# A change to a kernel

A Trainium2 kernel in raw Bass. Each change is traced through the code before it is run; then its result is given, and at the end why.

## The inputs

From the reference program:

~~~python
kernel_name = 'mk_sandwich_d1_jaxref_r4_f09347'
_drawn_inputs = setup_inputs
def setup_inputs(seed: int=0):
    np.random.seed(seed)
    _w = jnp.asarray
    def _L0_attn_setup():
        import jax, jax.numpy as jnp
        import numpy as np
        B, L, D, H = (4, 1024, 512, 16)
        HD = D // H
        EPS = 1e-09
        def phi(x):
            return jax.nn.elu(x) + 1.0
        key = jax.random.key(seed)
        k1, k2, k3 = jax.random.split(key, 3)
        x = jax.random.normal(k1, (B, L, D), dtype=jnp.float32)
        W_qkv = jax.random.normal(k2, (3 * D, D), dtype=jnp.float32) * D ** (-0.5)
        W_out = jax.random.normal(k3, (D, D), dtype=jnp.float32) * D ** (-0.5)
        return {'x': x, 'W_qkv': W_qkv, 'W_out': W_out}
    _L0_attn_in = _L0_attn_setup()
    def _L0_ffn_setup():
        import jax, jax.numpy as jnp
        import numpy as np
        GROUP_SIZE = 64
        def ternary_quant(w_fp32, g=GROUP_SIZE):
            w = w_fp32.astype(jnp.bfloat16)
            w_g = w.reshape(-1, g)
            scale = jnp.clip(jnp.mean(jnp.abs(w_g), axis=-1, keepdims=True), 1e-08, None)
            q = jnp.clip(jnp.round(w_g / scale), -1, 1)
            w_hat = (q * scale).reshape(w.shape)
            return w + jax.lax.stop_gradient(w_hat - w)
        def rms_norm(x):
            eps = jnp.finfo(x.dtype).eps.astype(jnp.float32)
            xf = x.astype(jnp.float32)
            inv = jax.lax.rsqrt(jnp.mean(xf * xf, axis=-1, keepdims=True) + eps)
            return (xf * inv).astype(x.dtype)
        key = jax.random.key(seed)
        k1, k2, k3 = jax.random.split(key, 3)
        B, S, D = (2, 512, 512)
        H = 4 * D
        x = jax.random.normal(k1, (B, S, D), dtype=jnp.float32).astype(jnp.bfloat16)
        w_gate_up = jax.random.normal(k2, (2 * H, D), dtype=jnp.float32) * 0.02
        w_proj = jax.random.normal(k3, (D, H), dtype=jnp.float32) * 0.02
        return {'x': x, 'w_gate_up': w_gate_up, 'w_proj': w_proj}
    _L0_ffn_in = _L0_ffn_setup()
    _d = {'L0_attn_x': _L0_attn_in['x'], 'L0_attn_W_qkv': _L0_attn_in['W_qkv'], 'L0_attn_W_out': _L0_attn_in['W_out'], 'L0_ffn_w_gate_up': _L0_ffn_in['w_gate_up'], 'L0_ffn_w_proj': _L0_ffn_in['w_proj']}
    _x0 = _d['L0_attn_x']
    _d['L0_attn_x'] = jax.random.normal(jax.random.fold_in(jax.random.key(seed), 1), (4, 1024, 512), dtype=_x0.dtype)
    del _x0
    return _d
def setup_inputs(seed=0):
    import zlib
    import numpy as np
    out = dict(_drawn_inputs(seed))
    spreads = {}
    factors = {}
    for name, (base, spread) in spreads.items():
        noise = np.random.default_rng([zlib.crc32(name.encode()), seed]).standard_normal(out[name].shape)
        drawn = base * np.exp(spread * noise) if base else spread * noise
        out[name] = jnp.asarray(drawn.astype(out[name].dtype))
    for name, factor in factors.items():
        out[name] = (out[name] * factor).astype(out[name].dtype)
    return out
~~~

## The kernel

This version passes the check below. Parts that the changes do not touch are left out, as marked.

~~~python
from contextlib import ExitStack
import concourse.bass as bass
from concourse import mybir
F32 = mybir.dt.float32
F32R = mybir.dt.float32r
BF16 = mybir.dt.bfloat16
FP16 = mybir.dt.float16
ALU = mybir.AluOpType
ACT = mybir.ActivationFunctionType
AX_X = mybir.AxisListType.X
P = 128
EPS_LN = 1e-5
# ... lines 13 to 21 left out
def sandwich_kernel(nc, x_in, w_qkv, w_out, w_gu, w_proj, out):
    B, L, D = x_in.shape
# ... lines 24 to 39 left out
    with ctx:
# ... lines 41 to 88 left out
        x1_b = sb("x1_b", [P, NT, D], F32, at_sets + 4 * NT * D)
# ... lines 90 to 139 left out
        TURNED = {0: [2], 1: [3], 2: [4], 3: [5]}
        for m in range(4, MT):
            n = TURNED[m - 1][-1] + 1
            TURNED[m] = [n, n + 1] if m % 2 == 0 else [n]
        assert TURNED[MT - 1] == [NBATCH - 1]
        QW = 2 * N
        QG = QW // GROUP
        RAW = 3
        PARTS = 1
        RING = 6
        raw_q = sb("raw_q", [P, RAW, N], F32)
# ... lines 151 to 160 left out
        raw_q_in = [sem(f"raw_q_in{i}") for i in range(RAW)]
# ... lines 162 to 252 left out
                else:
                    yield r, bank, wout_hi, wout_lo, slice((r - NG) * P, (r - NG + 1) * P)
        def half_source(b, i):
            kind, n = BATCHES[b]
            if kind == "gu":
                return w_gu[i * FF + n * P:i * FF + (n + 1) * P, :]
            return w_proj.rearrange("(r p) k -> p r k", p=P)[:, :, (2 * n + i) * P:(2 * n + i + 1) * P]
        def half_place(b, i):
            kind, n = BATCHES[b]
            if kind == "gu":
                return wgu_t[:, :, i * FF + n * P:i * FF + (n + 1) * P]
            return wproj_t[:, 2 * n + i].rearrange("p (r e) -> p r e", e=P)
        def own_instruction(eng):
            eng.sem_inc(passed_pool if eng is nc.gpsimd else passed_dve, 1)
        class Step:
            def __init__(self, which):
                self.odd = which % 2 == 1
                self.att = which < NC
                self.next = which < NC - 1
                self.early = which == NC - 1
                self.last = which == NC
                self.single = E_OUT if self.early else MT
        def run_steps(eng, step):
            for s in range(3, NC + 1):
                step(s, Step(s))
        block = ctx.enter_context(nc.Block())
        @block.sync
        def _(sp):
            def load_raw(i):
                if i < KD:
                    rows = w_qkv.rearrange("(s j p) k -> p j s k", s=3, p=P)[:, i]
                else:
                    rows = w_out.rearrange("(t p) k -> p t k", p=P)
                sp.dma_start(raw_a[i][:], rows).then_inc(raw_a_in[i], 16)
            def load_halves(first, last):
                for n in range(first, last):
                    if n >= RAW:
                        sp.wait_ge(q_wb, n - RAW + 1)
                    src = half_source(n // 2, n % 2)
                    dst = raw_q[:, n % RAW]
                    if len(src.shape) == 3:
                        dst = dst.rearrange("p (r e) -> p r e", e=P)
                    sp.dma_start(dst, src).then_inc(raw_q_in[n % RAW], 16)
            for t in range(NT):
                sp.dma_start(xn[:, t], x_ch[0][:, t]).then_inc(x0_in[t], 16)
            for i in range(KD + 1):
                load_raw(i)
            load_halves(0, RAW)
            sp.wait_ge(t1_done, KD)
            sp.dma_start(xn[:], x_ch[1]).then_inc(x_loaded, 16)
            sp.dma_start(x1[:], x_ch[0]).then_inc(xres_loaded, 16)
            load_halves(RAW, 20)
            sp.wait_ge(att_hi, 2 * KD)
            sp.wait_ge(att_lo, 2 * KD)
            sp.dma_start(x1_b[:], x_ch[1]).then_inc(xres_loaded, 16)
            load_halves(20, 30)
            sp.wait_ge(x1_ready, 2 * NT)
            sp.dma_start(out_ch[1], x1_b[:]).then_inc(kept_x1, 16)
            load_halves(30, 34)
            sp.wait_ge(t3_done, 2 * KD)
            sp.dma_start(xn[:], x_ch[2]).then_inc(x_loaded, 16)
            load_halves(34, 2 * NBATCH)
            sp.wait_ge(y_ready, NT)
            sp.wait_ge(kept_x1, 16)
            sp.dma_start(x1[:], out_ch[1]).then_inc(back_x1, 16)
            sp.dma_start(out_ch[0], xn[:]).then_inc(stored, 16)
            sp.wait_ge(stored, 16)
            sp.dma_start(xn[:], x_ch[3]).then_inc(x_loaded, 16)
            def finish(s, do):
                if do.last:
                    for t in range(NT):
                        sp.wait_ge(y_ready, at(NT, s - 1, t))
                        sp.dma_start(out_ch[s - 1][:, t], x1[:, t]).then_inc(stored, 16)
                    return
                sp.wait_ge(y_ready, NT * s)
                if do.att and not do.early:
                    sp.dma_start(x1[:], x_ch[s]).then_inc(xres_loaded, 16)
                sp.dma_start(out_ch[s - 1], xn[:]).then_inc(stored, 16)
            def step(s, do):
                if do.next:
                    sp.wait_ge(t3_done, KD * s)
                    sp.dma_start(xn[:], x_ch[s + 1]).then_inc(x_loaded, 16)
                if do.early:
                    sp.wait_ge(att_hi, KD * (s + 1))
                    sp.wait_ge(att_lo, KD * (s + 1))
                    sp.dma_start(x1_last[:], x_ch[s]).then_inc(xres_loaded, 16)
                finish(s, do)
            sp.wait_ge(back_x1, 16)
            finish(2, Step(2))
            run_steps(sp, step)
            sp.wait_ge(stored, 16 * (NC - 1 + NT))
        @block.tensor
        def _(pe):
            def transpose_raw(first, last):
                for r, bank, _, _, _ in weight_tiles(first, last):
                    i, n = divmod(r, 3) if r < NG else (KD, r - NG)
                    if n == 0:
                        pe.wait_ge(raw_a_in[i], 16)
                    if r >= 8:
                        pe.wait_ge(wa_hi, r - 3)
                        pe.wait_ge(wa_lo, r - 3)
                    elif r >= 4:
                        pe.wait_ge(xt_hi, r - 3)
                        pe.wait_ge(xt_lo, r - 3)
                    for k in range(KD):
                        done = pe.transpose(bank[:, k * P:(k + 1) * P], raw_a[i][:, n, k * P:(k + 1) * P], ident_f[:])
                    done.then_inc(wa_t, 1)
# ... lines 360 to 592 left out
            def feed_forward_of_both():
# ... lines 594 to 598 left out
                for m in range(BEHIND):
                    first, last = TURNED[m][0], TURNED[m][-1]
# ... lines 601 to 614 left out
                for m in range(BEHIND, MT):
                    first, last = TURNED[m][0], TURNED[m][-1]
# ... lines 617 to 692 left out
        def _(act):
# ... lines 694 to 697 left out
            def cast(b):
                wb = PLACES[b][0]
                if b >= RING:
                    act.wait_ge(q_t, 2 * (b - RING + 1))
                elif b < 4:
                    act.wait_ge(qkv_done, NG)
                else:
                    act.wait_ge(out_done, NT)
                for i in range(2):
                    n = 2 * b + i
                    act.wait_ge(raw_q_in[n % RAW], 16 * (n // RAW + 1))
                    act.activation(wb[:, i * N:(i + 1) * N], raw_q[:, n % RAW], ACT.Copy).then_inc(q_wb, 1)
            def put_half(b, i):
                act.wait_ge(q_t, 2 * b + i + 1)
                src = ps[3][:].rearrange("p (k n) -> p k n", n=P)
                kind, n = BATCHES[b]
                if kind == "gu":
                    act.activation(half_place(b, i), src, ACT.Copy).then_inc(q_out, 1)
                else:
                    if n == 0 and i == 0:
                        act.wait_ge(qkv_done, 2 * NG)
                    act.wait_ge(q_grow, n + 1)
                    act.activation(half_place(b, i), src, ACT.Copy,
                                   scale=grow[:, 2 * n + i:2 * n + i + 1]).then_inc(q_out, 1)
            def turn(b):
                kind, m = BATCHES[b]
                if kind == "gu":
                    act.wait_ge(q_shrink, m // 2 + 1)
                    if m >= 2:
                        act.wait_ge(q_t, 2 * (GU_AT[m - 2] + 1))
                    act.activation(diag[:, m % 2], unit_b[:], ACT.Copy, scale=shrink[:, m:m + 1]).then_inc(q_diag, 1)
            def turn_and_cast(b):
                if b + 2 < NBATCH:
                    turn(b + 2)
                if b + RING < NBATCH:
                    cast(b + RING)
# ... lines 734 to 751 left out
            def out_hi(s, j):
                act.wait_ge(att_out, at(KD, s, j))
                if s == 2:
                    act.wait_ge(FF_SECOND["pr_done"], j + 1)
                if j == 0 and s == 3:
                    act.wait_ge(FF_SECOND["pr_done"], MT)
                if j == 0 and s > 3:
                    act.wait_ge(out_done, NT * s)
                act.activation(outt_of(s, 0)[:, j], sets_of(s)[2][:, j % 2], ACT.Copy).then_inc(att_hi, 1)
            def x3_hi(f, tiles=range(KD), first_bank=0, x=x3t):
                for i, k in enumerate(tiles):
                    act.wait_ge(t3_done, at(KD, f, k))
                    act.activation(x[:, 0, k], ps[first_bank + i][:], ACT.Copy).then_inc(x3t_hi, 1)
            def hidden_gate(s, m, single=MT):
                f = s - 1
                q, c = ffn(f)
                act.wait_ge(q["gate_done"], at(MT, c, m))
                if m < 2:
                    act.wait_ge(q["acc_done"], (MT - 1) * c)
                elif m == 2:
                    act.wait_ge(q["sq_done"], at(MT, c, 0))
                else:
                    act.wait_ge(q["acc_done"], (MT - 1) * c + m - 2)
                if f == 1 and m == 0:
                    act.wait_ge(out_done, 2 * NT)
                act.activation(ht_of(f)[:, m % 2], pair_bank(f, m, 0, single)[:], ACT.Silu,
                               scale=1.0 / SCALE3).then_inc(q["silu_done"], 1)
            def hidden_hi(s, m):
                f = s - 1
                q, c = ffn(f)
                act.wait_ge(q["h_done"], at(MT, c, m))
                if f == 1:
                    if m == 0:
                        act.wait_ge(att_lo, 2 * KD)
                    if m == MT // 4:
                        act.wait_ge(kept_x1, 16)
                    if m == MT // 2:
                        act.wait_ge(FF_MAIN["pr_done"], EARLY)
                    if m == MT // 2 + EARLY:
                        act.wait_ge(ss_done, 1)
                    if m == 3 * MT // 4:
                        act.wait_ge(q_t, 2 * NBATCH)
                else:
                    if f == 0 and m == 0:
                        act.wait_ge(out_done, NT)
                    if f == 0 and m == EARLY:
                        act.wait_ge(out_done, 2 * NT)
                    if m == 0:
                        act.wait_ge(q["pr_done"], MT * c)
                    if m >= (HR + EARLY if f == 0 else HR):
                        act.wait_ge(q["pr_done"], at(MT, c, m - HR))
                act.activation(hid_of(f, 0, m), ht_of(f)[:, m % 2], ACT.Copy).then_inc(q["h_hi"], 1)
            def hidden_square(s, m):
                f = s - 1
                q, c = ffn(f)
                h = ht_of(f)[:, m % 2]
                act.wait_ge(q["h_lo"], at(MT, c, m))
                if m == 0 and f > 1:
                    act.wait_ge(ss_done, f)
                act.activation(acc_of(f)[:] if m == 0 else h, h, ACT.Square, scale=grow[:, m:m + 1]).then_inc(q["sq_done"], 1)
            def hidden(s, m, single=MT):
                hidden_gate(s, m, single)
                hidden_hi(s, m)
                hidden_square(s, m)
            def close(s, do):
                if do.next:
                    act.wait_ge(qkv_done, NG * (s + 1))
                    for k in range(KD):
                        act.wait_ge(t1_done, at(KD, s + 1, k))
                        act.activation(xnt[:, 0, k], ps[k][:], ACT.Copy).then_inc(xt_hi, 1)
            def step(s, do):
                if do.att:
                    features(s, 0), features(s, 1), out_hi(s, 0), features(s, 2)
                    x3_hi(s - 1)
                    out_hi(s, 1), features(s, 3)
                for m in range(MT):
                    hidden(s, m, do.single)
                    if do.early and E_OUT <= m < E_OUT + NT:
                        t = m - E_OUT
                        act.wait_ge(out_done, at(NT, s, t))
                        act.activation(o_last[:, t], ps[2 + t % 2][:], ACT.Copy).then_inc(o_kept, 1)
                    if do.early and m in (E_T3, E_T3 + 1):
                        k = 2 * (m - E_T3)
                        x3_hi(s, (k, k + 1), 2, x3t_last)
                    if m in (3, 5) and do.att:
                        out_hi(s, 1 + m // 2)
                close(s, do)
            def start():
                split_weights(0, 4)
                split_x(0)
                split_weights(4, 4 * KD)
                features(0, 0, True), features(0, 1, True), split_x(1)
                out_hi(0, 0), features(0, 2, True), out_hi(0, 1), features(0, 3, True)
                cast(0), cast(1), out_hi(0, 2), features(1, 0, True)
# ... lines 846 to 853 stand in the diff
                        put_half(b, 0)
                        if n == 0:
                            hidden_hi(1, m)
                        put_half(b, 1)
                        if m > 2:
                            turn_and_cast(b)
                        else:
                            cast(b + RING)
                    hidden_square(1, m)
                    if m == 1:
                        out_hi(1, 3)
                    if m == 2:
                        turn(5), turn(6)
                x3_hi(1, first_bank=4, x=x3t_b)
                for m in range(BEHIND, MT):
                    first, last, n = TURNED[m][0], TURNED[m][-1], m - BEHIND
                    hidden_gate(1, m), put_half(first, 0)
                    if n > 0:
                        hidden_square(2, n - 1)
                    hidden_hi(1, m)
                    if last > first:
                        put_half(first, 1)
                    hidden_gate(2, n), put_half(last, int(last == first)), hidden_square(1, m), hidden_hi(2, n)
                    if last > first:
                        put_half(last, 1)
                    for b in TURNED[m]:
                        turn_and_cast(b)
                for i in range(BEHIND):
                    n = MT - BEHIND + i
                    hidden_gate(2, n), hidden_square(2, n - 1)
                    if i < KD:
                        split_x(2, (i,), lambda k: ps[3])
                    hidden_hi(2, n)
                hidden_square(2, MT - 1)
                features(2, 0, True), features(2, 1, True), out_hi(2, 0), features(2, 2, True)
                out_hi(2, 1), features(2, 3, True), out_hi(2, 2), out_hi(2, 3)
                act.wait_ge(qkv_done, 3 * NG)
                split_x(3, bank=lambda k: ps[4 + k])
            start()
            run_steps(act, step)
        @block.gpsimd
        def _(pool):
            for n, (t, v) in enumerate(((ident_f, 0.0), (ident_b, 0.0), (unit_b, 0.0), (ones, 1.0), (mhalf, -0.5), (grs, GROUP * 1e-8))):
                pool.memset(t[:], v).then_inc(setup_done, 1)
            pool.wait_ge(setup_done, 6)
            for t, v in ((ident_f, 1.0), (ident_b, 1.0), (unit_b, UNIT)):
                pool.affine_select(out=t[:], in_=t[:], compare_op=ALU.not_equal, fill=v, base=0,
                                   pattern=[[-1, P]], channel_multiplier=1).then_inc(setup_done, 1)
            def part(a, i):
                return a[:, i * QW // PARTS:(i + 1) * QW // PARTS].rearrange("p (g e) -> p g e", e=GROUP)
            def spread(a, i):
                groups = a[:, i * QG // PARTS:(i + 1) * QG // PARTS]
                return groups.unsqueeze(2).to_broadcast([P, QG // PARTS, GROUP])
            def divide(b):
                wb, yq = PLACES[b]
                pool.wait_ge(q_rec, b + 1)
                for i in range(PARTS):
                    pool.tensor_tensor(part(yq, i), part(wb, i), spread(grs[:, b % RING, :, 0], i), ALU.mult).then_inc(q_y, 1)
            def row_power(i):
                pair = slice(2 * i, 2 * i + 2)
                bound, power, rest = row_bound[:, pair], grow[:, pair], shrink[:, pair]
                pool.wait_ge(q_bound, i + 1)
                pool.tensor_scalar(power, bound, LEADING_BIT, None, ALU.mult).then_inc(q_power, 1)
                pool.wait_ge(q_power, 2 * i + 1)
# ... lines 918 to 920 left out
            def scale_back(b):
                yq = PLACES[b][1]
                pool.wait_ge(q_tern, b + 1)
                for i in range(PARTS):
                    pool.tensor_tensor(part(yq, i), part(yq, i), spread(gsc[:, b % RING], i), ALU.mult).then_inc(q_wh, 1)
# ... lines 926 to 949 left out
            def scale_back_and_divide(b):
                if b + 2 < NBATCH:
                    scale_back(b + 2)
                if b + 4 < NBATCH:
                    power_and_divide(b + 4)
            def power_and_divide(b):
                divide(b)
                if BATCHES[b][0] == "gu" and BATCHES[b][1] % 2 == 1:
                    row_power(BATCHES[b][1] // 2)
# ... lines 959 to 966 left out
            def norm_x1(s, x1=x1, early=False):
                f = s - 1
                rstd("3", f)
                if early:
                    pool.wait_ge(t3_done, KD * f)
                elif f < 2:
                    pool.wait_ge(t1_done, KD * 2)
                    if f == 1:
                        pool.wait_ge(t3_done, KD)
                else:
                    pool.wait_ge(t1_done, KD * (s + 1))
                    pool.wait_ge(stored, 16 * f)
                own_instruction(pool)
                for t in range(NT):
                    pool.tensor_scalar(xn[:, t], x1[:, t], LN["3"]["rstd"][:, t:t + 1], LN["3"]["nb"][:, t:t + 1],
                                       ALU.mult, ALU.add).then_inc(xn3_ready, 1)
            def add_square(f, m):
                q, c = ffn(f)
                acc = acc_of(f)
                if m >= 1:
                    pool.wait_ge(q["sq_done"], at(MT, c, m))
                    if m > 1:
                        pool.wait_ge(q["acc_done"], (MT - 1) * c + m - 1)
                    pool.tensor_tensor(acc[:], acc[:], ht_of(f)[:, m % 2], ALU.add).then_inc(q["acc_done"], 1)
            def close(s, do):
                f = s - 1
                if s > 1:
                    rstd("f", f)
                x1_of = x1_last if do.last else x1
                y = x1 if do.last else xn
                if do.next:
                    pool.wait_ge(t1_done, KD * (s + 2))
                if s == 1:
                    pool.wait_ge(t1_done, 3 * KD)
                if do.early:
                    pool.wait_ge(t3_done, KD * (s + 1))
                if do.last:
                    pool.wait_ge(y_ready, NT * f)
                for t in range(NT):
                    pool.wait_ge(fin_x, at(NT, f, t))
                    own_instruction(pool)
                    pool.tensor_scalar(y[:, t], x1_of[:, t], 1.0, LN["f"]["nb"][:, t:t + 1], ALU.mult, ALU.add).then_inc(y_ready, 1)
            def step(s, do):
                if do.att:
                    finish_x1(s - 1), numden(s, 0), norm_x1(s), numden(s, 1), numden(s, 2), numden(s, 3)
                for m in range(MT):
                    add_square(s - 1, m)
                    if m == 9 and do.next:
                        norm_x(s + 1)
                    if do.early and m == E_ADD:
                        finish_x1(s, x1_last)
                    if do.early and m == E_NORM:
                        norm_x1(s + 1, x1=x1_last, early=True)
                close(s, do)
            def start():
                norm_x(0), numden(0, 0), norm_x(1), numden(0, 1), numden(0, 2), numden(0, 3)
                numden(1, 0), divide(0), scale_back(0), numden(1, 1), rstd("2", 0), divide(1), row_power(0)
                finish_x1_rows(0), norm_x1(1), scale_back(1), divide(2)
                numden(1, 2), scale_back(2), divide(3), row_power(1)
                scale_back(3), divide(4), numden(1, 3)
# ... lines 1027 to 1041 stand in the diff
                    if TURNED[m][-1] > b:
                        scale_back_and_divide(b + 1)
                    if n > 0:
                        add_square(1, n - 1)
                    if m == MT - 1:
                        norm_x(2)
                for m in range(MT - BEHIND, MT):
                    add_square(1, m - 1)
                    if m == MT - BEHIND + 1:
                        rstd("f", 0)
                add_square(1, MT - 1)
                close(1, Step(1))
                numden(2, 0), numden(2, 1), norm_x(3), numden(2, 2), numden(2, 3)
                close(2, Step(2))
            start()
            run_steps(pool, step)
        @block.vector
        def _(dve):
            def split_weights(first, last):
                for r, bank, hi, lo, cols in weight_tiles(first, last):
                    dve.wait_ge(wa_hi, r + 1)
                    dve.tensor_tensor(lo[:, :, cols], bank[:].rearrange("p (k n) -> p k n", k=KD),
                                      hi[:].bitcast(F32)[:, :, cols], ALU.subtract).then_inc(wa_lo, 1)
            def scale(b):
                if b < NBATCH:
                    scale_sums(b), scale_rest(b)
            def scale_sums(b):
                if b < NBATCH:
                    dve.wait_ge(q_wb, 2 * (b + 1))
                    dve.tensor_reduce(grs[:, b % RING, :, 0], PLACES[b][0][:].rearrange("p (g e) -> p g e", e=GROUP), AX_X, ALU.add,
                                      apply_absolute_value=True).then_inc(q_sum, 1)
            def scale_rest(b):
                if b >= NBATCH:
                    return
                scales = gsc[:, b % RING]
                dve.wait_ge(q_sum, b + 1)
                dve.tensor_reduce(scales, grs[:, b % RING], AX_X, ALU.max).then_inc(q_scale, 1)
                dve.wait_ge(q_scale, b + 1)
                dve.reciprocal(grs[:, b % RING, :, 0], scales).then_inc(q_rec, 1)
                kind, m = BATCHES[b]
                if kind == "gu":
                    dve.tensor_reduce(row_max[:, m], scales.rearrange("p (h g) -> p h g", h=2), AX_X, ALU.max).then_inc(q_max, 1)
                    if m % 2 == 1:
                        dve.wait_ge(q_max, m + 1)
                        dve.tensor_reduce(row_bound[:, m - 1:m + 1], row_max[:, m - 1:m + 1], AX_X, ALU.mult).then_inc(q_bound, 1)
            def row_shrink(i):
                pair = slice(2 * i, 2 * i + 2)
                dve.wait_ge(q_grow, i + 1)
                dve.reciprocal(shrink[:, pair], grow[:, pair]).then_inc(q_shrink, 1)
            def shrink_turned(b):
                if b < NBATCH and BATCHES[b][0] == "gu" and BATCHES[b][1] % 2 == 1:
                    row_shrink(BATCHES[b][1] // 2)
            def ternary(b):
                if b >= NBATCH:
                    return
                y = PLACES[b][1][:]
                dve.wait_ge(q_y, PARTS * (b + 1))
                dve.tensor_scalar(y, y, 1.0 / GROUP, -1.0 / GROUP, ALU.min, ALU.max).then_inc(q_clip, 1)
                dve.wait_ge(q_clip, b + 1)
                dve.tensor_scalar(y, y, ROUND, ROUND, ALU.add, ALU.subtract).then_inc(q_tern, 1)
            def diff(b):
                if b >= NBATCH:
                    return
                wb, yq = PLACES[b]
                dve.wait_ge(q_wh, PARTS * (b + 1))
                dve.tensor_tensor(yq[:], yq[:], wb[:], ALU.subtract).then_inc(q_diff, 1)
            def stats(which, c, src, wait):
# ... lines 1109 to 1121 left out
                else:
                    eps = EPS_LN * (D // HEADS) if which == "2" else EPS_LN
                    scale = SCALE3 ** -2 if which == "3" else 1.0
                    dve.tensor_scalar(q["var"][:], q["mv"][:, :, 1], eps, scale, ALU.add, ALU.mult).then_inc(q["var_s"], 1)
# ... lines 1126 to 1132 left out
            def front(s, j, odd, start=False):
                front_features(s, j)
                front_products(s, j, start)
                front_sums(s, j, odd)
            def front_features(s, j):
                tq, tk, tr, ts = sets_of(s)
                d = j % 2
                dve.wait_ge(phi_act, at(2 * KD, s, 2 * j))
                dve.scalar_tensor_tensor(tq[:, d], tq[:, d], 1.0, tr[:, d], ALU.min, ALU.add).then_inc(phiq, 1)
                dve.wait_ge(phi_act, at(2 * KD, s, 2 * j + 1))
                dve.scalar_tensor_tensor(tk[:, d], tk[:, d], 1.0, ts[:, d], ALU.min, ALU.add).then_inc(phik, 1)
            def front_products(s, j, start=False):
                tq, tk, tr, ts = sets_of(s)
                d = j % 2
                dve.wait_ge(qkv_done, at(NG, s, 3 * j + 2))
                dve.wait_ge(phiq, at(KD, s, j))
                dve.wait_ge(phik, at(KD, s, j))
                dve.tensor_tensor(tr[:, d], tk[:, d], qkv_bank(start, 3 * j + 2)[:], ALU.mult).then_inc(kv_done, 1)
            def front_sums(s, j, odd):
                tq, tk, tr, ts = sets_of(s)
                d = j % 2
                if odd:
                    dve.wait_ge(carry_done, 2 * KD * s)
                one = ones[:, 0:1].to_broadcast([P, N])
                dve.wait_ge(phik, at(KD, s, j))
                dve.tensor_tensor_scan(ts[:, d], one, tk[:, d], carry[:, 1, j:j + 1] if odd else 0.0,
                                       ALU.mult, ALU.add).then_inc(kc_done, 1)
                dve.wait_ge(kv_done, at(KD, s, j))
                dve.tensor_tensor_scan(tr[:, d], one, tr[:, d], carry[:, 0, j:j + 1] if odd else 0.0,
                                       ALU.mult, ALU.add).then_inc(kvc_done, 1)
                dve.wait_ge(kc_done, at(KD, s, j))
                dve.tensor_copy(carry[:, 1, j:j + 1], ts[:, d, N - 1:N]).then_inc(carry_done, 1)
                dve.wait_ge(kvc_done, at(KD, s, j))
                dve.tensor_copy(carry[:, 0, j:j + 1], tr[:, d, N - 1:N]).then_inc(carry_done, 1)
            def back_reciprocal(s, j):
                tq, tk, tr, ts = sets_of(s)
                d = j % 2
                dve.wait_ge(den_ready, at(KD, s, j))
                dve.reciprocal(tk[:, d], tk[:, d]).then_inc(rec_done, 1)
            def back_output(s, j):
                tq, tk, tr, ts = sets_of(s)
                d = j % 2
                dve.wait_ge(num_ready, at(KD, s, j))
                dve.wait_ge(rec_done, at(KD, s, j))
                dve.wait_ge(carry_done, 2 * KD * s + 2 * (j + 1))
                dve.tensor_tensor(tr[:, d], tq[:, d], tk[:, d], ALU.mult).then_inc(att_out, 1)
            def back_lo(s, j):
                tq, tk, tr, ts = sets_of(s)
                d = j % 2
                dve.wait_ge(att_hi, at(KD, s, j))
                if s == 2:
                    dve.wait_ge(FF_SECOND["pr_done"], KD + j + 1)
                dve.tensor_tensor(outt_of(s, 1)[:, j], tr[:, d], outt_of(s, 0).bitcast(F32)[:, j], ALU.subtract).then_inc(att_lo, 1)
            def back_split(s, j):
                back_output(s, j)
                back_lo(s, j)
# ... lines 1189 to 1196 left out
            def stats_x1(f, x1=x1):
                stats("3", f, lambda t: x1[:, t], lambda t: dve.wait_ge(x1_ready, at(NT, f, t)))
# ... lines 1199 to 1202 left out
            def hidden(f, m, single=MT):
                hidden_value(f, m, single)
                hidden_lo(f, m)
            def hidden_value(f, m, single=MT):
                q, c = ffn(f)
                h = ht_of(f)[:, m % 2]
                dve.wait_ge(q["silu_done"], at(MT, c, m))
                dve.wait_ge(q["up_done"], at(MT, c, m))
                dve.tensor_tensor(h, h, pair_bank(f, m, 1, single)[:], ALU.mult).then_inc(q["h_done"], 1)
            def hidden_lo(f, m):
                q, c = ffn(f)
                dve.wait_ge(q["h_hi"], at(MT, c, m))
                dve.tensor_tensor(hid_of(f, 1, m), ht_of(f)[:, m % 2], hid_of(f, 0, m), ALU.subtract).then_inc(q["h_lo"], 1)
# ... lines 1216 to 1241 left out
                stats("f", f, lambda t: ps[4 + t][:], before_tile)
                add_final(f, x1_last if do.last else x1)
                if do.att and not do.early:
                    stats_att(s)
            def step(s, do):
                f = s - 1
                if do.att:
                    front_features(s, 0), add_ln2(f), front_products(s, 0), front_sums(s, 0, do.odd)
                    stats_x1(f), back_reciprocal(s, 0), back_split(s, 0)
                    front(s, 1, do.odd), back_reciprocal(s, 1)
                    x3_lo(f), back_split(s, 1), front(s, 2, do.odd)
                    hidden_value(f, 0, do.single), front_features(s, 3), hidden_lo(f, 0), front_products(s, 3)
                    hidden_value(f, 1, do.single), front_sums(s, 3, do.odd), hidden_lo(f, 1)
                for m in range(MT):
                    if not do.att or m >= 2:
                        hidden(f, m, do.single)
                    if do.early and m == E_STATS2:
                        stats("2", s, lambda t: o_last[:, t], lambda t: dve.wait_ge(o_kept, t + 1))
                    if do.early and m == E_ADD:
                        add_ln2(s, x1_last, lambda t: o_last[:, t])
                    if do.early and m == E_STATS3:
                        stats_x1(s, x1_last)
                    if do.early and m in (E_T3, E_T3 + 1):
                        k = 2 * (m - E_T3)
                        x3_lo(s, (k, k + 1), 2, x3t_last)
                    if do.att and m in (2, 4):
                        back_reciprocal(s, 1 + m // 2)
                    if do.att and m in (3, 5):
                        back_split(s, 1 + m // 2)
                    if m == 8 and do.next:
                        stats_x(s + 1)
                close(s, do)
            def tile(s, j):
                d = (s, j + 1) if j < KD - 1 else (s + 1, 0)
                back_reciprocal(s, j)
                front_features(*d), front_products(*d, True)
                back_output(s, j)
                front_sums(*d, d[0] % 2 == 1)
                back_lo(s, j)
            def start():
                stats_x(0)
                split_weights(0, 4)
                split_x(0)
                split_weights(4, 4 * KD)
                front(0, 0, False, True), stats_x(1)
                tile(0, 0), split_x(1), tile(0, 1), tile(0, 2), tile(0, 3)
                scale(0), tile(1, 0), ternary(0), scale(1)
                stats_att(0)
                add_ln2(0), row_shrink(0), stats_x1(0), diff(0)
# ... lines 1291 to 1314 stand in the diff
                    hidden_value(0, m), diff(b + 1), hidden_lo(0, m), ternary(b + 2)
                    shrink_turned(b + 3), scale(b + 4), hidden_value(1, n)
                    if TURNED[m][-1] > b:
                        diff(b + 2)
                    hidden_lo(1, n)
                    if TURNED[m][-1] > b:
                        ternary(b + 3), shrink_turned(b + 4), scale(b + 5)
                    if m == MT - 2:
                        stats_x(2)
                def before_first(t):
                    if t == 0:
                        dve.wait_ge(FF_MAIN["pr_done"], MT)
                def before_second(t):
                    if t == 0:
                        dve.wait_ge(FF_SECOND["pr_done"], MT)
                for i in range(BEHIND):
                    n = MT - BEHIND + i
                    hidden_value(1, n)
                    if i < KD:
                        split_x(2, (i,), lambda k: ps[3])
                    hidden_lo(1, n)
                    if i == 1:
                        read_square_sums(0)
                        stats("f", 0, lambda t: ps[4 + t][:], before_first)
                    if i == 2:
                        add_final(0)
                front_features(2, 0), read_square_sums(1), front_products(2, 0, True), front_sums(2, 0, False)
                tile(2, 0), stats_x(3), tile(2, 1), tile(2, 2)
                back_reciprocal(2, 3), back_output(2, 3), back_lo(2, 3)
                split_x(3, bank=lambda k: ps[4 + k])
                stats("f", 1, lambda t: ps[t][:], before_second)
                dve.wait_ge(back_x1, 16)
                add_final(1, first_bank=0)
                stats_att(2)
            start()
            run_steps(dve, step)
_INS = ['L0_attn_x', 'L0_attn_W_qkv', 'L0_attn_W_out', 'L0_ffn_w_gate_up', 'L0_ffn_w_proj']
_OUTS = [((4, 1024, 512), 'float32')]
def kernel(**inputs):
    import numpy as _np
    import concourse.bacc as _bacc
    from concourse import mybir as _mybir
    from concourse.bass_utils import run_bass_kernel_spmd as _run
    nc = _bacc.Bacc("TRN2", target_bir_lowering=False, num_devices=1, dynamic_dma_scratch_size=1024)
    arrays, args = {}, []
    for name in _INS:
        a = _np.ascontiguousarray(inputs[name])
        arrays[f"in_{name}_dram"] = a
        args.append(nc.dram_tensor(f"in_{name}_dram", a.shape, _mybir.dt.from_np(a.dtype), kind="ExternalInput").ap())
# ... lines 1364 to 1370 left out
~~~

## The check

Each version is built for the chip and then run in the instruction-level simulator with its race detector on. The run must end, and the outputs must be finite and agree with the reference within bounds. A version can fail by a data race, a semaphore race, a deadlock, NaN or inf, wrong values, a read of memory that it has not written, or a refusal by the build. The simulator fills memory that was never written with NaN and refuses most reads of bytes that still belong to an earlier tile. The race detector takes semaphore waits and drains, with what follows from them, as order. Queue order serves between TensorE's matmuls and transposes, except in the row-tile case below; on another engine it does not order a compute instruction's write after an earlier compute instruction's read, whatever the distance. It also counts as data races, when nothing orders them, two engines on one PSUM bank and 32-partition quadrant, reads included; two matmuls from different row tiles of one tiling mode into one bank and quadrant; and two Pool instructions in which different Q7 cores both read or both write the same 16 partitions, the cores being counted from each operand's start partition. A wait on an engine's compute instruction covers its earlier compute instructions. Most reads of SBUF or PSUM bytes last written under another tensor's name are refused, padding included.

## Change 1, to the kernel above

~~~diff
--- before.py
+++ after.py
@@ -846,8 +846,8 @@
                 cast(2), out_hi(0, 3), features(1, 1, True)
                 cast(3), out_hi(1, 0), features(1, 2, True)
                 cast(4), turn(0), turn(1), out_hi(1, 1), put_half(0, 0), put_half(0, 1), features(1, 3, True), cast(5)
-                x3_hi(0), put_half(1, 0), hidden_gate(1, 0), put_half(1, 1), turn(2), turn(3), cast(6), cast(7)
-                hidden_hi(1, 0), put_half(2, 0), put_half(2, 1), cast(8), hidden_square(1, 0), out_hi(1, 2)
+                x3_hi(0), put_half(1, 0), hidden_gate(1, 0), put_half(1, 1), turn(2), turn(3), cast(6)
+                hidden_hi(1, 0), cast(7), put_half(2, 0), put_half(2, 1), cast(8), hidden_square(1, 0), out_hi(1, 2)
                 for m in range(1, BEHIND):
                     hidden_gate(1, m)
                     for n, b in enumerate(TURNED[m]):
@@ -1027,15 +1027,18 @@
                 scale_back(4), divide(5), power_and_divide(6), add_square(0, 1)
                 scale_back(5), divide(7), add_square(0, 2), scale_back(6), power_and_divide(8)
                 for m in range(3, BEHIND):
-                    if m == 5:
-                        norm_x1(2, x1_b)
-                    for b in TURNED[m]:
-                        scale_back(b + 2), power_and_divide(b + 4)
-                    add_square(0, m)
+                    b = TURNED[m][0]
+                    scale_back(b + 2)
                     if m == 3:
                         rstd("2", 1)
                     if m == 4:
                         finish_x1_rows(1, x1_b)
+                    power_and_divide(b + 4)
+                    if m == 4:
+                        norm_x1(2, x1_b)
+                    if TURNED[m][-1] > b:
+                        scale_back(b + 3), power_and_divide(b + 5)
+                    add_square(0, m)
                 for m in range(BEHIND, MT):
                     b, n = TURNED[m][0], m - BEHIND
                     scale_back_and_divide(b), add_square(0, m)
@@ -1291,24 +1294,24 @@
                 back_reciprocal(1, 1), ternary(1), scale(2), back_output(1, 1)
                 front_features(1, 2), back_lo(1, 1), front_products(1, 2, True), x3_lo(0), diff(1)
                 front_sums(1, 2, True), scale(3), ternary(2)
-                hidden_value(0, 0), diff(2), back_reciprocal(1, 2), row_shrink(1), ternary(3), hidden_lo(0, 0), scale(4)
-                front_features(1, 3), front_products(1, 3, True), back_output(1, 2), front_sums(1, 3, True), back_lo(1, 2)
-                diff(3), ternary(4), scale(5), hidden_value(0, 1), back_reciprocal(1, 3)
-                hidden_lo(0, 1), scale(6), back_split(1, 3)
-                diff(4), ternary(5), scale(7), hidden_value(0, 2), row_shrink(2), hidden_lo(0, 2)
+                hidden_value(0, 0), row_shrink(1), diff(2), ternary(3), hidden_lo(0, 0), scale(4)
+                back_reciprocal(1, 2), front_features(1, 3), front_products(1, 3, True), back_output(1, 2)
+                diff(3), ternary(4), hidden_value(0, 1), back_lo(1, 2), front_sums(1, 3, True)
+                scale(5), hidden_lo(0, 1), scale(6), diff(4), ternary(5), scale(7)
+                back_reciprocal(1, 3), hidden_value(0, 2), row_shrink(2), hidden_lo(0, 2), back_split(1, 3)
                 diff(5), ternary(6), scale(8)
                 for m in range(3, BEHIND):
                     b = TURNED[m][0]
-                    if m == 5:
-                        stats_x1(1, x1_b)
                     hidden_value(0, m), diff(b + 1), hidden_lo(0, m), ternary(b + 2)
-                    shrink_turned(b + 3), scale(b + 4)
-                    if TURNED[m][-1] > b:
-                        diff(b + 2), ternary(b + 3), shrink_turned(b + 4), scale(b + 5)
                     if m == 3:
                         stats_att(1, 4)
                     if m == 4:
                         add_ln2(1, x1_b, lambda t: ps[4 + t][:])
+                    shrink_turned(b + 3), scale(b + 4)
+                    if m == 4:
+                        stats_x1(1, x1_b)
+                    if TURNED[m][-1] > b:
+                        diff(b + 2), ternary(b + 3), shrink_turned(b + 4), scale(b + 5)
                 x3_lo(1, first_bank=4, x=x3t_b)
                 for m in range(BEHIND, MT):
                     n, b = m - BEHIND, TURNED[m][0]
~~~

### Trace

1. The hunks, in the diff's order.
 - Act, `start()`: `cast(7)` moves from before `hidden_hi(1, 0)` to after it. It touches `raw_q`, `PLACES[7][0]` and `q_wb`.
 - Pool, loop `range(3, BEHIND)`: `rstd("2", 1)`, `finish_x1_rows(1, x1_b)` and `norm_x1(2, x1_b)` move earlier, among `scale_back` and `power_and_divide`; `add_square(0, m)` goes last. It touches `x1_b`, `xn`, `q_wh`, `q_y`, `xn3_ready`.
 - DVE, five straight lines: `row_shrink(1)` moves up, and the attention tiles (1,2) and (1,3) move down. `back_split(1, 3)` now stands after `hidden_lo(0, 2)`. It touches `q_shrink`, `att_out`, `att_lo`, the sets, and `ht_of(0)`.
 - DVE, loop `range(3, BEHIND)`: `stats_x1(1, x1_b)` moves from the head of m = 5 into m = 4, and `stats_att(1, 4)` and `add_ln2(1, ...)` move up within their trips.

2. Act, the moved cast. `cast(7)` has b = 7 ≥ RING = 6, so it waits `q_t` ≥ 2*(7-6+1) = 4, then `raw_q_in[14 % 3]` ≥ 16*5 and `raw_q_in[15 % 3]` ≥ 16*6. `put_half(1, 1)` ahead of it already waits `q_t` ≥ 2*1+1+1 = 4. Half n = 14 is loaded after `q_wb` ≥ 12 and n = 15 after `q_wb` ≥ 13. Casts 0 to 6 give 14 increments before `cast(7)`, and both halves lie under the limit 20 of `load_halves(RAW, 20)`. Casts keep their number order, so the `q_wb` counts keep their meaning.

3. Does the cast now stand behind something that needs it? Ahead of it is `hidden_hi(1, 0)`, with f = 0, waiting `h_done` for m = 0 and `out_done` ≥ NT. `h_done` comes from DVE `hidden_value(0, 0)`, whose predecessors end with `scale(3), ternary(2)`; these need only casts up to 3. DVE's first consumer of cast 7 is `scale(7)`, after `hidden_lo(0, 1)`. Nothing printed before `hidden_hi(1, 0)` depends on cast 7.

4. DVE, `row_shrink(1)`. It waits `q_grow` ≥ 2, raised by Pool's `row_power(1)` after `divide(3)`. That needs `q_rec` ≥ 4 and `q_bound` ≥ 2, both from scales DVE has already issued if the second pair of gate rows falls in batches up to 3, as Pool's `divide(3), row_power(1)` indicates. Pool's `scale_back(2)` before it needs `q_tern` ≥ 3, from `ternary(2)`. Pool's `numden(1, 2)` is left out of the print; `front_sums(1, 2, True)` precedes on DVE. On Act, `turn(2)` and `turn(3)` wait `q_shrink`; the reciprocal now comes directly after `hidden_value(0, 0)`, which needs only `hidden_gate(1, 0)`, issued before those turns.

5. DVE next: `diff(2), ternary(3), hidden_lo(0, 0), scale(4)`. `hidden_lo(0, 0)` needs Act's `hidden_hi(1, 0)`, which stands behind `turn(3), cast(6)`. `cast(6)` waits `q_t` ≥ 2, already covered. `scale(4)` needs `q_wb` ≥ 10, from `cast(4)`, long past.

6. DVE next: `back_reciprocal(1, 2), front_features(1, 3), front_products(1, 3, True), back_output(1, 2)`. Set index d for j = 3 is 1, and tile (1,1) used d = 1 before it, finished with `back_lo(1, 1)`. Act's `features(1, 3, True)` precedes `cast(5)`. Then `diff(3), ternary(4), hidden_value(0, 1), back_lo(1, 2)`. Does Act reach `hidden_gate(1, 1)` before it needs anything later? Before that gate stands `out_hi(1, 2)`, waiting `att_out` ≥ at(KD, 1, 2), raised by `back_output(1, 2)`. That stands before `hidden_value(0, 1)` on DVE, so this pair is in a workable order.

7. The same question for tile 3. DVE's new line is:
 `back_reciprocal(1, 3), hidden_value(0, 2), row_shrink(2), hidden_lo(0, 2), back_split(1, 3)`.
 The increment of `att_out` for (1,3) is inside `back_split` → `back_output`: `dve.tensor_tensor(tr[:, d], tq[:, d], tk[:, d], ALU.mult).then_inc(att_out, 1)`. It is now issued after `hidden_value(0, 2)`, which waits `dve.wait_ge(q["silu_done"], at(MT, c, m))` with f = 0 and m = 2.

8. Who raises that `silu_done`? Act's `hidden_gate(s, m, ...)` uses f = s - 1, so the third gate of f = 0 is `hidden_gate(1, 2)`. It is issued in `for m in range(1, BEHIND):` at m = 2. The trips run thus:
 - m = 1: `hidden_gate(1, 1)`; with `TURNED[1] = [3]`, `put_half(3, 0)`, `hidden_hi(1, 1)`, `put_half(3, 1)`, `cast(9)`; `hidden_square(1, 1)`; then `if m == 1: out_hi(1, 3)`.
 - m = 2: `hidden_gate(1, 2)` first.
 Hence `out_hi(1, 3)` precedes `hidden_gate(1, 2)` on Act, and the diff leaves that loop alone.

9. `out_hi(1, 3)` starts with `act.wait_ge(att_out, at(KD, s, j))`, the count for the last tile of s = 1: four outputs of s = 0 plus four of s = 1. DVE before its `hidden_value(0, 2)` has issued `tile(0, 0)` to `tile(0, 3)`, `tile(1, 0)`, `back_output(1, 1)` and `back_output(1, 2)`: 4 + 3 = 7 increments. The eighth is in the blocked `back_split(1, 3)`. Is another source possible? The only printed increment of `att_out` is in `back_output`, and the only printed increment of `silu_done` is in `hidden_gate`. Act's later gates, of f = 1 too, stand behind the same `out_hi(1, 3)`.

10. So Act waits for DVE's `back_output(1, 3)`, while DVE waits for Act's `hidden_gate(1, 2)`. In the old order `back_split(1, 3)` stood before `hidden_value(0, 2)`, so the cycle is new. No timing breaks it: both waits sit in in-order instruction streams, each ahead of the other's producer.

11. Remaining places, briefly. Pool's `norm_x1(2, x1_b)` now runs at m = 4 after `power_and_divide(10)`, and `stats_x1(1, x1_b)` on DVE stands after `scale(b + 4)` with b = 6, that is `scale(10)`, the one that divide needs. `cast(10)` comes at Act's m = 2 and reads halves 20 and 21, which SP loads only after `att_lo` ≥ 2*KD. That too depends on `back_lo(1, 3)`, which never issues. These places lie beyond the stop.

12. Weighing. The certain fault is the two-engine cycle of steps 7 to 10, met on every schedule in `start()`. No ordering fault was established in the code before it. The forecast is that Act stalls at `out_hi(1, 3)`, DVE stalls at `hidden_value(0, 2)`, and the run never ends.

Verdict before the run: it deadlocks (chance of passing: 2 in 100).

### Result

The version deadlocked.

~~~text
DeadlockException: Deadlock detected!
simulate(): machine quiescent with 22 timeline(s) still parked — deadlock:
  Core 0: DVE waits for ACT, ACT waits for DVE.
  Core 0: DVE is stuck at I-10124 (EventSemaphore, just before kernel.py:1214): silu_done (Sem186) is 2 and must be >= 3. ACT I-6895 (Activation, kernel.py:777) would add 1, but comes 2 instructions after I-6892, where ACT is stuck; 109 more instructions would add to it.
  Core 
~~~

## Trying a fix

Steps 7 to 10 found it: DVE's `silu_done`, 2 and needing 3, awaits ACT I-6895, the third gate, behind I-6892, likely `out_hi(1, 3)`; the message is cut there. The eighth `att_out` must precede `hidden_value(0, 2)`; moving `back_split(1, 3)` also advances `att_lo`.

~~~diff
--- before.py
+++ after.py
@@ -1299,5 +1299,5 @@
                 diff(3), ternary(4), hidden_value(0, 1), back_lo(1, 2), front_sums(1, 3, True)
                 scale(5), hidden_lo(0, 1), scale(6), diff(4), ternary(5), scale(7)
-                back_reciprocal(1, 3), hidden_value(0, 2), row_shrink(2), hidden_lo(0, 2), back_split(1, 3)
+                back_reciprocal(1, 3), back_split(1, 3), hidden_value(0, 2), row_shrink(2), hidden_lo(0, 2)
                 diff(5), ternary(6), scale(8)
                 for m in range(3, BEHIND):
~~~

`back_output(1, 3)` then needs only tile 3's sums and quotient, so `out_hi(1, 3)` can run, `back_lo(1, 3)` follows and `hidden_gate(1, 2)` is reached. `cast(9)` and `hidden_square(1, 1)` ahead of it need only earlier DVE work. The moved norm work at m = 3 and 4 also pairs up in order between Pool and DVE. The risk is a left-out TensorE wait on `att_lo`, or a race in the moved lines that the stop hid. Chance of passing: 85 in 100.

The patched version passed the check.

The run confirms that the cycle is gone and that nothing behind it fails the check; the patched version was not run on a chip. It cures the fault, giving up only the place of `back_split(1, 3)` behind `hidden_value(0, 2)`. The cause's "must precede" holds only for Act's present order. The forecast's "need only earlier DVE work" is false: `cast(9)` also waits for `q_t` and `raw_q_in`. The forecast also rested on left-out lines: `back_output(1, 3)` waits for `num_ready`, whose producer is not printed.

## Why change 1 failed

The deciding rule is in the code: a wait in an in-order stream must not stand ahead of an increment that the wait's own producer needs first. The first kernel has the same order of `out_hi(1, 3)` and `hidden_gate(1, 2)` on Act and was protected by `back_split(1, 3)` standing ahead of `hidden_value(0, 2)` on DVE.

A chip would hang too: the Trainium skill (Debugging Trainium Hangs) names unsatisfiable waits as a cause, and ScalarE and VectorE queues are strict FIFO.

The trace in hindsight. The forecast before the first run was right, and steps 7 to 10 decided it.

Step 4 is false where `hidden_value(0, 0)` "needs only `hidden_gate(1, 0)`": it also waits on `q["up_done"]`, whose producer is not printed. The verdict does not rest on this.

Step 4 also rested on the left-out `numden` and on an assumed place for the second gate pair in `BATCHES`. The trace named no second fault. The moves in step 11 lay beyond the first stop; the patched version keeps them and passed.

To carry over. When work is reordered on one in-order engine, check for each wait that now stands ahead of an increment whether its producer on another engine stands, directly or through further waits, behind a wait for that same increment.
